# A change to a kernel

A Trainium2 kernel in raw Bass for eight cores. Each change is traced through the code before it is run; then its result is given, and at the end why.

## The inputs

From the reference program:

~~~python
kernel_name = 'mk_seq_postln_d1_jaxref_2048_fbcebd'
def setup_inputs(seed: int = 0):
    np.random.seed(seed)
    _w = jnp.asarray
    def _L0_attn_setup():
        import jax, jax.numpy as jnp
        import numpy as np
        D_MODEL = 2048
        N_HEADS = 16
        HEAD_DIM = D_MODEL // N_HEADS
        NEG_BIG = -1e+30
        key = jax.random.key(seed)
        ks = jax.random.split(key, 9)
        B, T = (2, 2048)
        s_in = 1.0 / np.sqrt(D_MODEL)
        s_hd = 1.0 / np.sqrt(D_MODEL)
        return {'q_input': jax.random.normal(ks[0], (B, T, D_MODEL), dtype=jnp.float32), 'Wq': jax.random.normal(ks[1], (D_MODEL, D_MODEL), dtype=jnp.float32) * s_in, 'bq': jnp.zeros((D_MODEL,), dtype=jnp.float32), 'Wk': jax.random.normal(ks[2], (HEAD_DIM, D_MODEL), dtype=jnp.float32) * s_in, 'bk': jnp.zeros((HEAD_DIM,), dtype=jnp.float32), 'Wv': jax.random.normal(ks[3], (HEAD_DIM, D_MODEL), dtype=jnp.float32) * s_in, 'bv': jnp.zeros((HEAD_DIM,), dtype=jnp.float32), 'Wo': jax.random.normal(ks[4], (D_MODEL, D_MODEL), dtype=jnp.float32) * s_hd, 'bo': jnp.zeros((D_MODEL,), dtype=jnp.float32)}
    _L0_attn_in = _L0_attn_setup()
    def _L0_ffn_setup():
        import jax, jax.numpy as jnp
        import numpy as np
        B, S, D, H = (4, 2048, 2048, 8192)
        def fwht(x):
            orig_shape = x.shape
            n = orig_shape[-1]
            x = x.reshape(-1, n)
            h = 1
            while h < n:
                xb = x.reshape(-1, n // (2 * h), 2, h)
                a = xb[:, :, 0, :]
                b = xb[:, :, 1, :]
                x = jnp.stack([a + b, a - b], axis=2).reshape(-1, n)
                h *= 2
            scale = jnp.asarray(1.0 / np.sqrt(n), dtype=x.dtype)
            return (x * scale).reshape(orig_shape)
        key = jax.random.key(seed)
        kx, k1, k2, k3 = jax.random.split(key, 4)
        x = jax.random.normal(kx, (B, S, D), dtype=jnp.float32)
        W1 = jax.random.normal(k1, (H, D), dtype=jnp.float32) * (1.0 / np.sqrt(D))
        W2 = jax.random.normal(k2, (D, H), dtype=jnp.float32) * (1.0 / np.sqrt(H))
        W3 = jax.random.normal(k3, (H, D), dtype=jnp.float32) * (1.0 / np.sqrt(D))
        return {'x': x, 'W1': W1, 'W2': W2, 'W3': W3}
    _L0_ffn_in = _L0_ffn_setup()
    _d = {
        "L0_attn_q_input": _L0_attn_in["q_input"],
        "L0_attn_Wq": _L0_attn_in["Wq"],
        "L0_attn_bq": _L0_attn_in["bq"],
        "L0_attn_Wk": _L0_attn_in["Wk"],
        "L0_attn_bk": _L0_attn_in["bk"],
        "L0_attn_Wv": _L0_attn_in["Wv"],
        "L0_attn_bv": _L0_attn_in["bv"],
        "L0_attn_Wo": _L0_attn_in["Wo"],
        "L0_attn_bo": _L0_attn_in["bo"],
        "L0_ffn_W1": _L0_ffn_in["W1"],
        "L0_ffn_W2": _L0_ffn_in["W2"],
        "L0_ffn_W3": _L0_ffn_in["W3"],
    }
    _x0 = _d["L0_attn_q_input"]
    _d["L0_attn_q_input"] = jax.random.normal(jax.random.fold_in(jax.random.key(seed), 1), (2, 4096, 2048), dtype=_x0.dtype)
    del _x0
    return _d
~~~

## The kernel

This version passes the check below. Parts that the changes do not touch are left out, as marked.

~~~python
import contextlib
import numpy as np
import ml_dtypes
import concourse.bass as bass
import concourse.mybir as mybir
from concourse.alu_op_type import AluOpType as ALU
from concourse.bass_utils import run_bass_kernel_spmd
F32 = mybir.dt.float32
BF16 = mybir.dt.bfloat16
F16 = mybir.dt.float16
U8 = mybir.dt.uint8
AF = mybir.ActivationFunctionType
AX = mybir.AxisListType
B, T, D, HN, HD, HF = 2, 4096, 2048, 16, 128, 8192
DC = D // 128
J = 8
NG = 4
SC = float(1.0 / np.sqrt(128.0))
FW = float(1.0 / np.sqrt(8192.0))
NEG = -1.0e30
EPS_LN = 1.0e-5
def build_program():
    nc = bass.Bass("TRN2", target_bir_lowering=False)
    XBT = nc.dram_tensor("XBT", [D, T], BF16, kind="ExternalInput")
    XW = nc.dram_tensor("XW", [128, DC * 1536], BF16, kind="ExternalInput")
    XOWN = nc.dram_tensor("XOWN", [1024, D], F32, kind="ExternalInput")
    WQH = nc.dram_tensor("WQH", [12, 128, DC * 128], BF16, kind="ExternalInput")
    WKS = nc.dram_tensor("WKS", [128, DC * 128], BF16, kind="ExternalInput")
    WVS = nc.dram_tensor("WVS", [128, DC * 128], BF16, kind="ExternalInput")
    WOS = nc.dram_tensor("WOS", [4, 128, 16 * 512], BF16, kind="ExternalInput")
    W1S = nc.dram_tensor("W1S", [64, 128, DC * 128], BF16, kind="ExternalInput")
    W3S = nc.dram_tensor("W3S", [64, 128, DC * 128], BF16, kind="ExternalInput")
    W2S = nc.dram_tensor("W2S", [4, 32, 128, 1024], BF16, kind="ExternalInput")
    BQC = nc.dram_tensor("BQC", [128, 16], F32, kind="ExternalInput")
    BKC = nc.dram_tensor("BKC", [128, 1], F32, kind="ExternalInput")
    BVR = nc.dram_tensor("BVR", [128, 128], F32, kind="ExternalInput")
    BOR = nc.dram_tensor("BOR", [128, D], F32, kind="ExternalInput")
    CONSTI = nc.dram_tensor("CONSTI", [128, 384], BF16, kind="ExternalInput")
    MASKI = nc.dram_tensor("MASKI", [128, 128], BF16, kind="ExternalInput")
    EPSI = nc.dram_tensor("EPSI", [128, 2], F32, kind="ExternalInput")
    OUT = nc.dram_tensor("OUT", [J, 128, D], F32, kind="ExternalOutput")
    HIDD = nc.dram_tensor("HIDD", [2, 128, 64, 512], BF16)
    stack = contextlib.ExitStack()
    with stack:
        ent = stack.enter_context
        def sem(name):
            return ent(nc.semaphore(name))
        GA = ent(nc.sbuf_tensor("GA", [128, 209920], U8))
        CB = ent(nc.sbuf_tensor("CB", [128, 384], BF16))
        BQ = ent(nc.sbuf_tensor("BQ", [128, 16], F32))
        BK = ent(nc.sbuf_tensor("BK", [128, 1], F32))
        BVB = ent(nc.sbuf_tensor("BVB", [128, 128], F32))
        RS = ent(nc.sbuf_tensor("RS", [128, 16], F32))
        LNS = ent(nc.sbuf_tensor("LNS", [128, 256], F32))
        EPSB = ent(nc.sbuf_tensor("EPSB", [128, 2], F32))
        PS = ent(nc.psum_tensor("PS", [128, 4096], F32))
# ... lines 57 to 77 left out
        dOUTR = sem("dOUTR")
        tK = sem("tK")
        tV = sem("tV")
        tQ = sem("tQ")
        tQK = sem("tQK")
        tAV = sem("tAV")
        tAT = sem("tAT")
        tO = sem("tO")
        tXT = sem("tXT")
        tG = sem("tG")
        tL = sem("tL")
        tP1 = sem("tP1")
        tP2 = sem("tP2")
        tP3 = sem("tP3")
        tP4 = sem("tP4")
        tP5 = sem("tP5")
        tP6 = sem("tP6")
        tP7 = sem("tP7")
        tH = sem("tH")
# ... lines 97 to 104 left out
        vRec = sem("vRec")
        vAN = sem("vAN")
        vAT = sem("vAT")
        vO = sem("vO")
        vBN = sem("vBN")
        vAggr = sem("vAggr")
        vNM = sem("vNM")
        vXT = sem("vXT")
        vT = sem("vT")
        vSW = sem("vSW")
# ... lines 115 to 123 left out
        vNM2 = sem("vNM2")
        sK = sem("sK")
        sQ = sem("sQ")
        sR7 = sem("sR7")
# ... lines 128 to 144 left out
        GB = GA.bitcast(BF16)
        GF = GA.bitcast(F32)
        GH = GA.bitcast(F16)
        def vb(off, n):
            return GB[:, off // 2: off // 2 + n]
        def vh(off, n):
            return GH[:, off // 2: off // 2 + n]
        def vf(off, n):
            return GF[:, off // 4: off // 4 + n]
        O_R = 0
        O_WO = 65536
        O_B = 131072
        O_C = 163840
        O_KT = 163840
        O_VP = 172032
        O_MASK = 180736
        O_PB = 181248
        O_PD = 187392
        O_AN = 191488
        O_BO = 197632
        O_XTM = 205824
        O_E = 196608
        O_XTB = 0
        O_WK = 49152
        O_WQ = 57344
        O_XW = 81920
        R = vf(O_R, J * D)
        kT = vb(O_KT, 4096)
        VW = 136
# ... lines 174 to 177 left out
        pdiag = [vb(O_PD + i * 1024, 512) for i in range(4)]
        attn = [vb(O_AN + i * 1024, 512) for i in range(2)]
        bo = vf(O_BO, 2048)
        x1tm = vh(O_XTM, 2048)
        qT4 = vb(O_B, DC * 1024).rearrange("p (k h x) -> p k h x", k=J, h=HN)
        attnT4 = qT4
        x1T4 = vh(O_B, DC * 1024).rearrange("p (k h x) -> p k h x", k=J, h=HN)
        woB = [vb(O_WO + i * 16384, 8192) for i in range(4)]
        hid = vb(O_WO, 64 * 512)
# ... lines 187 to 205 left out
        NHIN = 20
# ... lines 207 to 209 left out
        O_U = O_WO
# ... lines 211 to 217 left out
        IDN = CB[:, 0:128]
        H128 = CB[:, 128:256]
        NU = J * NG
        def n_exp(k, g):
            return NG * 4 * (k * (k + 1) // 2) + g * 4 * (k + 1)
        def n_full(k, g):
            return n_exp(k, g) - 4 * (k * NG + g)
        tiles = [(k, g, it) for k in range(J) for g in range(NG) for it in range(4 * (k + 1))]
        NT = len(tiles)
        def score_bank(n):
            return (0, 1, 7)[n % 3]
        def p_tile(k, g, it):
            if it < 4 * k:
                return pbuf[(n_full(k, g) + it) % 6]
            return pdiag[it - 4 * k]
        def cols(k, it):
            return max(0, it - 4 * k)
        def av_bank(u):
            return 2 + 2 * (u % 2)
        units = ([(0, 0), (1, 0), (0, 1), (1, 1)] + [(t, th) for t in range(2, 62) for th in (1, 0)]
                 + [(62, 0), (63, 0), (62, 1), (63, 1)])
        CLASSIC = (0, 1, 2, 3, 124, 125, 126, 127)
        def g_bank(n):
            return (2, 4, 0, 6)[n % 4]
        def h_bank(n):
            if n in CLASSIC:
                return g_bank(n)
            return abce(n // 2)[3 if n % 2 == 0 else 2]
        def kv_at(blk, v, i):
            t = 1 + 7 * (blk - 6) + 3 * v
            return t + (3 * i // 64 if v else 3 * i // 16)
        def o_from(k):
            return 23 + 79 * k
        def o_at(k, i):
            if k == J - 2 and i >= 48:
                return NT
            return o_from(k) + (72 if k == J - 2 else 54) * i // 64 + i // 16
        def rstd_at(k):
            return o_from(k) + 61
        def norm_at(k):
            return o_from(k) + 64
        def xt_at(k, c4):
            return o_from(k) + 67 + 2 * c4
        def turn_at(u):
            return 3 if u < 2 * NG else 5
        NP = 6
        def q_bank(h):
            return 2 * h
        def xt_slot(blk):
            return 2 if blk < 6 else blk - 6
        def xt_loads(blk):
            return blk + 1 if blk < 6 else 2
        def k_bank(blk):
            return 6 if blk >= 6 else 4 * (blk % 2) + 3
        def v_bank(blk):
            return 6 if blk >= 6 else 4 * (blk % 2)
        def abce(tau):
            return [4 * (tau % 2) + i for i in range(4)]
        def row_stats(k):
            return LNS[:, k * 32:k * 32 + 32]
        def s2_bank(i):
            return (1, 0, 7, 6)[i % 4]
        def heads(t):
            return t.rearrange("p (h x) -> p h x", h=4)
        def tensor(e):
            def mm(out, lhsT, rhs, start, stop, tp=None):
                if tp is None:
                    return e.matmul(out, lhsT, rhs, start=start, stop=stop,
                                    skip_group_check=True)
                return e.matmul(out, lhsT, rhs, start=start, stop=stop,
                                skip_group_check=True, tile_position=tp)
            def q_mm(h, c, w):
                for th in range(2):
                    m = mm(pb[q_bank(h) + th][:], w, xw3[:, c, th * 512:th * 512 + 512],
                           c == 0, c == DC - 1)
                if c == DC - 1:
                    m.then_inc(tQ, 1)
            def q_product(bank, w, x, start):
                for c in range(8):
                    m = mm(pb[bank][:], w[:, c * 128:c * 128 + 128], x(c), start and c == 0, c == 7)
                return m
            def q_pair(p):
                a, b, c, e4 = abce(p)
                w, w2 = wqh[2 * p % 6], wqh[(2 * p + 1) % 6]
                if p < 2:
                    e.wait_ge(sQ, 2 * p + 1)
                else:
                    e.wait_ge(sR7, p - 1)
                    e.wait_ge(vV, p - 1)
                    e.wait_ge(sK, p - 1)
                e.wait_ge(dWQH[2 * p % 6], 16 * (p // 3 + 1))
                if p == 0:
                    e.wait_ge(vU, 13)
                q_product(a, w[:, 0:1024], lambda i: ux1[:, i, :], True).then_inc(tP1, 1)
                e.wait_ge(vSW, 5 * p + 1)
                if p < 2:
                    e.wait_ge(vQ, 2 * p + 2)
                q_product(e4, qs4[p % 2], lambda i: xw3[:, i, 0:512], True).then_inc(tP4, 1)
                e.wait_ge(sSB, p + 1)
                e.wait_ge(vSW, 5 * p + 2)
# ... lines 318 to 332 left out
            def k_mm(blk, c):
                m = mm(pb[k_bank(blk)][:], wkB[:, c * 128:c * 128 + 128],
                       xtb[xt_slot(blk)][:, c * 512:c * 512 + 512], c == 0, c == DC - 1)
                if c == DC - 1:
                    m.then_inc(tK, 1)
            def v_mm(blk, i):
                kt, c = i // 16, i % 16
                m = mm(pb[v_bank(blk)][:, kt * 128:kt * 128 + 128],
                       xtb[xt_slot(blk)][:, c * 512 + kt * 128:c * 512 + kt * 128 + 128],
                       wvB[:, c * 128:c * 128 + 128], c == 0, c == DC - 1)
                if i == 63:
                    m.then_inc(tV, 1)
            def kv_block(blk):
                if blk == 0:
                    e.wait_ge(dWK, 16)
                    e.wait_ge(dWV, 16)
                e.wait_ge(dXTB[xt_slot(blk)], 16 * xt_loads(blk))
                e.wait_ge(sS4, blk + 1)
                for c in range(DC):
                    k_mm(blk, c)
                e.wait_ge(sR7, blk + 1)
                for i in range(64):
                    v_mm(blk, i)
# ... lines 356 to 362 left out
            def turn(u):
                e.wait_ge(vAN, u + 1)
                for j in range(4):
                    m = mm(pb[av_bank(u)][:, j * 128:j * 128 + 128],
                           attn[u % 2][:, j * 128:j * 128 + 128], IDN, True, True)
                m.then_inc(tAT, 1)
            def av(k, g, it):
                u = k * NG + g
                nn = n_exp(k, g) + it
                if it == 0 and u >= 2:
                    e.wait_ge(vAT, u - 1)
                if it == 0 and g == 0:
                    e.wait_ge(vV, k + 1)
                e.wait_ge(sE, nn + 1)
                for q in range(cols(k, it), 4):
                    o = av_bank(u) * 512 + q * 256
                    m = mm(PS[:, o:o + 129], p_tile(k, g, it)[:, q * 128:q * 128 + 128],
                           vP3[:, it, 0:129], it == 0 and q % 2 == 0, it == 4 * k + q)
                m.then_inc(tAV, 1)
            def o_mm(k, i, bank):
                oc, h = i // 16, i % 16
                if i == 0:
                    e.wait_ge(vAT, NG * (k + 1))
                if h == 0 and k == 0:
                    e.wait_ge(dWO[oc], 16)
                m = mm(pb[bank][:], attnT4[:, k, h, :],
                       woB[oc][:, h * 512:h * 512 + 512], h == 0, h == HN - 1)
                if h == HN - 1:
                    m.then_inc(tO, 1)
            def x1_turn(k, c4, bank):
                if c4 == 0:
                    e.wait_ge(vNM, k + 1)
                for ci in range(4):
                    c = c4 * 4 + ci
                    m = mm(pb[bank][:, ci * 128:ci * 128 + 128], x1tm[:, c * 128:c * 128 + 128], IDN,
                           True, True)
                m.then_inc(tXT, 1)
            def beside(nn):
                for blk in (6, 7):
                    for c in range(16):
                        if kv_at(blk, 0, c) == nn:
                            if c == 0:
                                e.wait_ge(dXTB[xt_slot(blk)], 16 * xt_loads(blk))
                                if blk == 6:
                                    e.wait_ge(sK, 6)
                                else:
                                    e.wait_ge(vV, 7)
                            k_mm(blk, c)
                    for i in range(64):
                        if kv_at(blk, 1, i) == nn:
                            if i == 0:
                                e.wait_ge(sK, blk + 1)
                            v_mm(blk, i)
                for k in range(J - 1):
                    for i in range(64):
                        if o_at(k, i) == nn:
                            if i == 0 and k == 0:
                                e.wait_ge(vV, 8)
                            elif i == 0:
                                e.wait_ge(vXT, 4 * k)
                            elif i % 16 == 0:
                                e.wait_ge(vO, 4 * k + i // 16)
                            o_mm(k, i, 6)
                    for c4 in range(4):
                        if k < J - 2 and xt_at(k, c4) == nn:
                            if c4 == 0:
                                e.wait_ge(vO, 4 * k + 4)
                            else:
                                e.wait_ge(vXT, 4 * k + c4)
                            x1_turn(k, c4, 6)
            e.wait_ge(dCB, 16)
            e.wait_ge(dMask, 16)
            e.wait_ge(vInit, 1)
            e.wait_ge(sR6, NP)
            e.wait_ge(vL2, NP)
            for k in range(J):
                for g in range(NG):
                    u = k * NG + g
                    for it in range(4 * (k + 1)):
                        nn = n_exp(k, g) + it
                        if g == 0 and it == 0:
                            e.wait_ge(sK, k + 1)
                        if nn == 2:
                            e.wait_ge(vV, 6)
                        if nn >= 3:
                            e.wait_ge(sE, nn - 2)
                        cs = slice(cols(k, it) * 32, 128)
                        m = mm(heads(pb[score_bank(nn)])[:, :, cs], kT[:, it * 128:it * 128 + 128],
                               qT4[:, k, 4 * g:4 * g + 4, cs], True, it < 4 * k)
                        if it >= 4 * k:
                            q4 = it - 4 * k
                            m = mm(heads(pb[score_bank(nn)])[:, :, q4 * 32:q4 * 32 + 32], IDN,
                                   heads(maskP), False, True)
                        m.then_inc(tQK, 1)
                        if nn >= 2:
                            av(*tiles[nn - 2])
                        if it == turn_at(u) and u > 0:
                            turn(u - 1)
                        beside(nn)
            av(*tiles[NT - 2])
            av(*tiles[NT - 1])
            beside(NT)
            turn(NU - 1)
            for i in range(64):
                oc = i // 16
                bank = (0, 1, 7, 6)[oc]
                if i == 48:
                    for c4 in range(4):
                        x1_turn(6, c4, 2 + c4)
                    e.wait_ge(vO, 28)
                o_mm(7, i, bank)
            def chain(n, w, bank):
                th = units[n][1]
                for c in range(DC):
                    m = mm(pb[bank][:], w[:, c * 128:c * 128 + 128],
                           x1T4[:, 4 * th:4 * th + 4, c, :], c == 0, c == DC - 1)
                return m
            def h128(n):
                e.wait_ge(vHM, n + 1)
                mm(pb[h_bank(n)][:], H128, hbuf[n % 2], True, True).then_inc(tH, 1)
            def classic(n):
                ci = CLASSIC.index(n)
                tau, th = units[n]
                if n < 2:
                    e.wait_ge(vXT, 16)
                    e.wait_ge(sXT, n + 1)
                elif n < 4:
                    e.wait_ge(sXT, 4)
                    e.wait_ge(vXT, 28)
                elif n == 124:
                    e.wait_ge(sHid, 122)
                elif n == 125:
                    e.wait_ge(sSil, 124)
                elif n == 126:
                    e.wait_ge(sSil, 122)
                else:
                    e.wait_ge(sHid, 124)
                e.wait_ge(dW1[tau % 3], 16 * (tau // 3 + 1))
                chain(n, w1b[tau % 3], g_bank(n)).then_inc(tG, 1)
                if n == 1:
                    e.wait_ge(vO, 32)
                    for c4 in range(4):
                        x1_turn(7, c4, (0, 1, 7, 6)[c4])
                if n == 124:
                    h128(122)
                elif n > 0:
                    h128(n - 1)
                if n < 2:
                    e.wait_ge(vXT, 25 + n)
                e.wait_ge(dW3[tau % 3], 16 * (tau // 3 + 1))
                chain(n, w3b[tau % 3], g_bank(n) + 1).then_inc(tL, 1)
                if n == 124:
                    h128(123)
            def product(bank, w, x, start):
                for c in range(8):
                    m = mm(pb[bank][:], w[:, c * 128:c * 128 + 128], x(c), start and c == 0, c == 7)
                return m
            def fast(tau):
                j = tau - 2 + NP
                a, b, c, e4 = abce(tau)
                if tau == 2:
                    e.wait_ge(sHid, 3)
                    e.wait_ge(vT, 16)
                else:
                    e.wait_ge(sSil, 2 * (tau - 2) + 1)
                e.wait_ge(dW1[tau % 3], 16 * (tau // 3 + 1))
                product(a, w1b[tau % 3][:, 0:1024], lambda i: tx1[:, :, i, :], True).then_inc(tP1, 1)
                h128(2 * tau - 2 if tau > 2 else 3)
                if tau > 2:
                    e.wait_ge(sHid, 2 * (tau - 2) + 1)
                e.wait_ge(vSW, 5 * j + 1)
                product(e4, ws4[tau % 2], lambda i: x1T4[:, 0:4, i, :], True).then_inc(tP4, 1)
                if tau > 2:
                    h128(2 * tau - 1)
# ... lines 537 to 539 left out
                e.wait_ge(vSW, 5 * j + 3)
                product(a, ws7[tau % 2], lambda i: x1T4[:, 4:8, 8 + i, :], False).then_inc(tP7, 1)
                e.wait_ge(sSC, j + 1)
                e.wait_ge(dW3[tau % 3], 16 * (tau // 3 + 1))
# ... lines 544 to 547 left out
                e.wait_ge(vSW, 5 * j + 5)
                product(b, ws6[tau % 2], lambda i: x1T4[:, 0:4, 8 + i, :], False).then_inc(tP6, 1)
            for n in range(4):
                classic(n)
# ... lines 552 to 555 left out
            def stage2(tg, mp):
                p = 32 * tg + mp
                e.wait_ge(dHin[p % NHIN], 16 * (p // NHIN + 1))
                if p == 0:
                    e.wait_ge(vHM, 127)
                    e.wait_ge(sHid, 127)
                elif p == 1:
                    e.wait_ge(vHM, 128)
                    e.wait_ge(sHid, 128)
                else:
                    e.wait_ge(sH2, p - 1)
                    e.wait_ge(vH2, p - 1)
                for a in range(2):
                    b = s2_bank(2 * p + a) * 512
                    for j in range(2):
                        m = mm(PS[64 * j:64 * j + 64, b:b + 512],
                               CB[64 * a:64 * a + 64, 256 + 64 * a:320 + 64 * a],
                               hin[p % NHIN][64 * a:64 * a + 64, j * 512:j * 512 + 512],
                               True, True, (64 * a, 64 * j))
                    m.then_inc(tS2, 1)
            def down(ps_, m, tt):
                tg, pair = ps_ // 4, 32 * ps_ + m // 2
                if ps_ % 4 == 0 and tt == 0:
                    i = 64 * tg + m
                    if i % 2 == 0:
# ... lines 581 to 625 left out
        def vector(e):
            e.memset(vP3[:, :, 128:129], 1.0).then_inc(vInit, 1)
            def q_out(h):
                e.wait_ge(tQ, h + 1)
                e.tensor_scalar_add(qT4[:, 4:8, h, :], heads(pb[q_bank(h) + 1]),
                                    BQ[:, h:h + 1]).then_inc(vQ, 1)
            def v_out(blk):
                e.wait_ge(tV, blk + 1)
                e.tensor_add(vP3[:, 4 * blk:4 * blk + 4, 0:128], heads(pb[v_bank(blk)]),
                             BVB[:].unsqueeze(1).to_broadcast([128, 4, 128])).then_inc(vV, 1)
            def wq_loaded(p):
                e.wait_ge(dWQH[2 * p % 6], 16 * (p // 3 + 1))
                e.wait_ge(dWQH[(2 * p + 1) % 6], 16 * (p // 3 + 1))
                if p >= 2:
                    e.wait_ge(tP6, p - 1)
            def wq_sum(p, i):
# ... lines 642 to 648 left out
                elif i == 2:
                    m = e.tensor_add(qs7[q], a11, a12)
                elif i == 3:
                    m = e.tensor_add(qs5[q], a21, a22)
                else:
                    m = e.tensor_add(qs6[q], a12, a22)
                m.then_inc(vSW, 1)
            def x_sum(c, i):
# ... lines 657 to 659 left out
                if i == 1:
                    e.wait_ge(dXW[8 + c], 16)
                    e.wait_ge(dXW[9 + c], 16)
                    m = e.tensor_sub(t1, b12, b22)
                elif i == 5:
                    m = e.tensor_sub(t5, b11, b12)
                elif i == 2:
                    e.wait_ge(vU, 2 * c + 1)
                    m = e.tensor_sub(t2, b11, t1)
                else:
                    e.wait_ge(vU, 2 * c + 3)
                    m = e.tensor_sub(t3, t2, b21)
                m.then_inc(vU, 1)
            def q_pair(p):
                a, b, c, e4 = abce(p)
                h = 4 + 2 * p
                if p < NP - 1:
                    wq_loaded(p + 1)
                    for i in range(5):
                        wq_sum(p + 1, i)
                e.wait_ge(sS4, p + 1)
                e.wait_ge(tP3, p + 1)
                e.tensor_sub(qT4[:, 0:4, h + 1, :], heads(r4s), heads(pb[b])).then_inc(vL1, 1)
                e.wait_ge(tP5, p + 1)
                e.tensor_sub(qT4[:, 4:8, h + 1, :], heads(r4s), heads(pb[c])).then_inc(vL2, 1)
# ... lines 685 to 707 left out
            def divide(u):
                ps = PS[:, av_bank(u) * 512:av_bank(u) * 512 + 1024].rearrange("p (h x) -> p h x", h=4)
                rs = RS[:, (u % 2) * 8:(u % 2) * 8 + 4]
                rec = RS[:, (u % 2) * 8 + 4:(u % 2) * 8 + 8]
                e.wait_ge(tAV, n_exp(*divmod(u + 1, NG)))
                e.tensor_scalar_add(rs, ps[:, :, 128], 1e-30).then_inc(vSum, 1)
                e.wait_ge(vSum, u + 1)
                e.reciprocal(rec, rs).then_inc(vRec, 1)
                e.wait_ge(vRec, u + 1)
                if u >= 2:
                    e.wait_ge(tAT, u - 1)
                e.tensor_mul(heads(attn[u % 2]), ps[:, :, 0:128],
                             rec.unsqueeze(2).to_broadcast([128, 4, 128])).then_inc(vAN, 1)
            def turned(u):
                k, g = u // NG, u % NG
                e.wait_ge(tAT, u + 1)
                e.tensor_copy(attnT4[:, k, 4 * g:4 * g + 4, :].rearrange("p h (q x) -> p h q x", q=4),
                              pb[av_bank(u)].rearrange("p (q h x) -> p h q x", q=4, h=4)).then_inc(vAT, 1)
            def o_out(k, oc, bank):
                r = R[:, k * 2048 + oc * 512:k * 2048 + oc * 512 + 512]
                st = row_stats(k)
                if oc == 0:
                    e.wait_ge(pBO, k + 1)
                e.wait_ge(tO, 4 * k + oc + 1)
                e.tensor_add(r, pb[bank][:], r).then_inc(vO, 1)
                e.wait_ge(vO, 4 * k + oc + 1)
                e.bn_stats(st[:, oc * 6:oc * 6 + 6], r).then_inc(vBN, 1)
                if oc == 3:
                    e.wait_ge(vBN, 4 * k + 4)
                    e.bn_aggr(st[:, 24:26], st[:, 0:24]).then_inc(vAggr, 1)
            def norm(k):
                st = row_stats(k)
                e.wait_ge(sRs, k + 1)
                e.wait_ge(tXT, 4 * k)
                e.tensor_scalar(x1tm, R[:, k * 2048:k * 2048 + 2048], st[:, 24:25], st[:, 27:28],
                                op0=ALU.subtract, op1=ALU.mult).then_inc(vNM, 1)
            def x1_turned(k, c4, bank):
                e.wait_ge(tXT, 4 * k + c4 + 1)
                e.tensor_copy(x1T4[:, k, c4 * 4:c4 * 4 + 4, :], heads(pb[bank])).then_inc(vXT, 1)
            def beside(nn):
                for blk in (6, 7):
                    if kv_at(blk, 1, 63) == nn:
                        v_out(blk)
                for k in range(J - 1):
                    for oc in range(4):
                        if o_at(k, 16 * oc + 15) == nn:
                            o_out(k, oc, 6)
                    if k < J - 2 and norm_at(k) == nn:
                        norm(k)
                    for c4 in range(4):
                        if k < J - 2 and xt_at(k, c4) == nn:
                            x1_turned(k, c4, 6)
            for k in range(J):
                for g in range(NG):
                    u = k * NG + g
                    for it in range(4 * (k + 1)):
                        nn = n_exp(k, g) + it
                        if it == 1 and u > 0:
                            divide(u - 1)
                        if it == turn_at(u) and u > 0:
                            turned(u - 1)
                        beside(nn)
            divide(NU - 1)
            turned(NU - 1)
            o_out(6, 3, 6)
            norm(6)
            for oc in range(3):
                o_out(7, oc, (0, 1, 7, 6)[oc])
            for c4 in (1, 3):
                x1_turned(6, c4, 2 + c4)
            o_out(7, 3, 6)
            norm(7)
            def hidden(n, lin):
                if n >= 2:
                    e.wait_ge(tH, n - 1)
                e.wait_ge(sSil, n + 1)
                e.tensor_mul(hbuf[n % 2], silu[n % 2], lin).then_inc(vHM, 1)
            def classic(n):
                e.wait_ge(tL, CLASSIC.index(n) + 1)
                hidden(n, pb[g_bank(n) + 1][:])
            def x_sums(k):
                b11, b21 = x1T4[:, k, 0:8, :], x1T4[:, k, 8:16, :]
                b12, b22 = x1T4[:, 4 + k, 0:8, :], x1T4[:, 4 + k, 8:16, :]
                e.tensor_sub(tx1[:, k], b12, b22).then_inc(vT, 1)
                e.tensor_sub(tx5[:, k], b11, b12).then_inc(vT, 1)
                e.wait_ge(vT, 4 * k + 1)
                e.tensor_sub(tx2[:, k], b11, tx1[:, k]).then_inc(vT, 1)
                e.wait_ge(vT, 4 * k + 3)
                e.tensor_sub(tx3[:, k], tx2[:, k], b21).then_inc(vT, 1)
            def w_sums(tau):
                p = tau % 2
                a11, a12 = w1b[tau % 3][:, 0:1024], w1b[tau % 3][:, 1024:2048]
                a21, a22 = w3b[tau % 3][:, 0:1024], w3b[tau % 3][:, 1024:2048]
                e.wait_ge(dW1[tau % 3], 16 * (tau // 3 + 1))
                e.wait_ge(dW3[tau % 3], 16 * (tau // 3 + 1))
                if tau >= 4:
                    e.wait_ge(tP6, NP + tau - 3)
                e.tensor_add(ws4[p], a11, a21).then_inc(vSW, 1)
                e.tensor_sub(ws2[p], a11, a22).then_inc(vSW, 1)
                e.tensor_add(ws7[p], a11, a12).then_inc(vSW, 1)
                e.tensor_add(ws5[p], a21, a22).then_inc(vSW, 1)
                e.tensor_add(ws6[p], a12, a22).then_inc(vSW, 1)
# ... lines 810 to 822 left out
            def norm_rows(k):
                st = row_stats(k)
                r = R[:, k * 2048:k * 2048 + 2048]
                e.wait_ge(pBO, k + 1)
                e.tensor_scalar(r, r, st[:, 24:25], st[:, 27:28],
                                op0=ALU.subtract, op1=ALU.mult).then_inc(vNR, 1)
            classic(0)
            x_sums(0)
            x_sums(1)
            for c4 in (1, 3):
                x1_turned(7, c4, (0, 1, 7, 6)[c4])
            e.wait_ge(sXT, 2)
            e.wait_ge(vXT, 26)
            x_sums(2)
            classic(1)
            e.wait_ge(sXT, 4)
            e.wait_ge(vXT, 28)
            x_sums(3)
            w_sums(2)
            classic(2)
            norm_rows(6)
            norm_rows(7)
            classic(3)
            for tau in range(2, 62):
                fast(tau)
            for n in range(124, 128):
                classic(n)
            def s2_out(i):
                m = i % 64
                e.wait_ge(tS2, i + 1)
                e.tensor_copy(hid[:, m * 512:m * 512 + 512], pb[s2_bank(i)][:]).then_inc(vH2, 1)
            def quarter(ps_, tt):
                k, dq = 4 * (ps_ // 4) + tt, ps_ % 4
                if tt < 3:
                    e.wait_ge(tDend, 3 * ps_ + tt + 1)
                else:
                    e.wait_ge(tW2, 32 * (ps_ + 1))
                r = R[:, k * 2048 + dq * 512:k * 2048 + dq * 512 + 512]
                if k < 6:
                    e.wait_ge(pNM, k + 1)
                else:
                    e.wait_ge(vNR, k - 5)
                e.tensor_add(r, pb[2 + tt][:], r).then_inc(vD, 1)
                e.wait_ge(vD, 4 * ps_ + tt + 1)
                e.bn_stats(row_stats(k)[:, dq * 6:dq * 6 + 6], r).then_inc(vBN2, 1)
            def normalise(k):
                st = row_stats(k)
                x = R[:, k * 2048 + 1024:k * 2048 + 2048]
                e.wait_ge(vBN2, 16 * (k // 4) + 12 + k % 4 + 1)
                e.bn_aggr(st[:, 24:26], st[:, 0:24]).then_inc(vAggr2, 1)
                e.wait_ge(sRs2, k + 1)
                e.wait_ge(vAggr2, k + 1)
                e.tensor_scalar(st[:, 28:29], st[:, 24:25], st[:, 27:28], -1.0,
                                op0=ALU.mult, op1=ALU.mult).then_inc(vNB2, 1)
                e.tensor_scalar(x, x, st[:, 24:25], st[:, 27:28],
                                op0=ALU.subtract, op1=ALU.mult).then_inc(vNM2, 1)
# ... lines 879 to 896 left out
        def scalar(e):
            def q_out(h):
                e.wait_ge(tQ, h + 1)
                e.activation(qT4[:, 0:4, h, :], heads(pb[q_bank(h)]), AF.Identity,
                             bias=BQ[:, h:h + 1]).then_inc(sQ, 1)
            def k_out(blk):
                e.wait_ge(tK, blk + 1)
                e.activation(kT[:, blk * 512:blk * 512 + 512], pb[k_bank(blk)][:], AF.Identity,
                             bias=BK[:]).then_inc(sK, 1)
            def q_pair(p):
                a, b, c, e4 = abce(p)
# ... lines 908 to 930 left out
            for p in range(NP):
                q_pair(p)
                k_out(p)
            full = [n_exp(k, g) + it for k in range(J) for g in range(NG) for it in range(4 * k)]
            def full_at(f):
                return full[f]
            def rstd(k):
                st = row_stats(k)
                e.wait_ge(vAggr, k + 1)
                e.activation(st[:, 26:27], st[:, 25:26], AF.Ln, bias=EPSB[:, 1:2]).then_inc(sLn, 1)
                e.wait_ge(sLn, k + 1)
                e.activation(st[:, 27:28], st[:, 26:27], AF.Exp, scale=-0.5).then_inc(sRs, 1)
            def x1_turned(k, c4, bank):
                e.wait_ge(tXT, 4 * k + c4 + 1)
                e.copy(x1T4[:, k, c4 * 4:c4 * 4 + 4, :], heads(pb[bank])).then_inc(sXT, 1)
            e.wait_ge(vInit, 1)
            e.wait_ge(dEPS, 16)
            for k in range(J):
                for g in range(NG):
                    u = k * NG + g
                    for it in range(4 * (k + 1)):
                        nn = n_exp(k, g) + it
                        e.wait_ge(tQK, nn + 1)
                        if it >= 4 * k:
                            if u >= 1:
                                e.wait_ge(tAV, n_exp(k, g) - 4 + it - 4 * k + 1)
                        else:
                            f = n_full(k, g) + it
                            if f >= 6:
                                e.wait_ge(tAV, full_at(f - 6) + 1)
                        q4 = cols(k, it)
                        e.activation(p_tile(k, g, it).rearrange("p (q h x) -> p h q x", q=4, h=4)[:, :, q4:4, :],
                                     pb[score_bank(nn)].rearrange("p (h q x) -> p h q x", q=4, h=4)[:, :, q4:4, :],
                                     AF.Exp, scale=SC).then_inc(sE, 1)
                        for blk in (6, 7):
                            if kv_at(blk, 0, 15) == nn:
                                k_out(blk)
                        for kn in range(J - 2):
                            if rstd_at(kn) == nn:
                                rstd(kn)
            rstd(6)
            for c4 in (0, 2):
                x1_turned(6, c4, 2 + c4)
            rstd(7)
            def hid_out(n):
                e.wait_ge(tH, n + 1)
                if n >= 4:
                    e.wait_ge(dHst[n % 4], 16 * (n // 4))
                e.activation(hst[n % 4], pb[h_bank(n)][:], AF.Identity,
                             scale=FW if n in CLASSIC else -FW).then_inc(sHid, 1)
            def gate(n, bank):
                if n >= 2:
                    e.wait_ge(vHM, n - 1)
                e.activation(silu[n % 2], pb[bank][:], AF.Silu).then_inc(sSil, 1)
            def classic(n):
                e.wait_ge(tG, CLASSIC.index(n) + 1)
                gate(n, g_bank(n))
                if n == 1:
                    for c4 in (0, 2):
                        x1_turned(7, c4, (0, 1, 7, 6)[c4])
                if n == 124:
                    hid_out(122)
                    hid_out(123)
                elif n > 0:
                    hid_out(n - 1)
            def fast(tau):
# ... lines 997 to 1001 left out
                e.copy(pb[b][:], pb[a][:]).then_inc(sSB, 1)
                hid_out(2 * tau - 2 if tau > 2 else 3)
                e.wait_ge(tP4, j + 1)
                e.wait_ge(vL2, j)
# ... lines 1006 to 1020 left out
            def s2_out(i):
                m = i % 64
                e.wait_ge(tS2, i + 1)
                e.copy(hid[:, m * 512:m * 512 + 512], pb[s2_bank(i)][:]).then_inc(sH2, 1)
            def normalise(k):
                st = row_stats(k)
                x = R[:, k * 2048:k * 2048 + 1024]
                e.wait_ge(vAggr2, k + 1)
                e.activation(st[:, 26:27], st[:, 25:26], AF.Ln, bias=EPSB[:, 1:2]).then_inc(sLn2, 1)
                e.wait_ge(sLn2, k + 1)
                e.activation(st[:, 27:28], st[:, 26:27], AF.Exp, scale=-0.5).then_inc(sRs2, 1)
                e.wait_ge(sRs2, k + 1)
                e.wait_ge(vNB2, k + 1)
                e.activation(x, x, AF.Identity, bias=st[:, 28:29],
                             scale=st[:, 27:28]).then_inc(sNM2, 1)
# ... lines 1036 to 1043 left out
        def gpsimd(e):
# ... lines 1045 to 1051 left out
            for h in range(12):
                if h >= 6:
                    e.wait_ge(vSW, 5 * (h // 2 - 2))
                    e.wait_ge(tP3 if h % 2 else tP1, h // 2 - 2)
                e.dma_start(wqh[h % 6], WQH[h]).then_inc(dWQH[h % 6], 16)
            e.wait_ge(tP6, NP)
# ... lines 1058 to 1060 left out
            def bias(k):
                r = R[:, k * 2048:k * 2048 + 2048]
                e.wait_ge(dR[min(k, 2)], 16 if k < 2 else 96)
                e.tensor_add(r, r, bo).then_inc(pBO, 1)
            def norm(k):
                st = row_stats(k)
                r = R[:, k * 2048:k * 2048 + 2048]
                e.wait_ge(vNM, k + 1)
                e.tensor_scalar(r, r, st[:, 24:25], st[:, 27:28],
                                op0=ALU.subtract, op1=ALU.mult).then_inc(pNM, 1)
            bias(0)
            bias(1)
            for k in range(6):
                norm(k)
                if k < 3:
                    bias(2 * k + 2)
                    bias(2 * k + 3)
            e.wait_ge(tAV, NT)
            e.wait_ge(pBO, 8)
            for tau in range(3):
                e.dma_start(w1b[tau], W1S[tau]).then_inc(dW1[tau], 16)
                e.dma_start(w3b[tau], W3S[tau]).then_inc(dW3[tau], 16)
            for tau in range(3, 64):
# ... lines 1084 to 1089 left out
                if tau < 5:
                    e.wait_ge(tL, tau)
                else:
                    e.wait_ge(tP3, NP + tau - 4)
                e.dma_start(w3b[tau % 3], W3S[tau]).then_inc(dW3[tau % 3], 16)
            e.wait_ge(pBO, 8)
            for i in range(64):
                tg, mp = i // 32, i % 32
                if i == 0:
                    for sl in range(4):
                        e.wait_ge(dHst[sl], 16 * (32 if sl < 2 else 31))
                if i == 4:
                    e.wait_ge(tL, 8)
# ... lines 1103 to 1118 left out
        def sync(e):
# ... lines 1120 to 1123 left out
            def xt_load(blk, c, n):
                src = XBT.rearrange("(c p) s -> p c s", p=128)[:, c:c + n, blk * 512:blk * 512 + 512]
                e.dma_start(xtb[xt_slot(blk)].rearrange("p (c s) -> p c s", c=16)[:, c:c + n, :], src
                            ).then_inc(dXTB[xt_slot(blk)], 16)
# ... lines 1128 to 1140 left out
            def r_load(k):
                e.dma_start(R[:, k * 2048:k * 2048 + 2048],
                            XOWN[k * 128:k * 128 + 128, :]).then_inc(dR[min(k, 2)], 16)
            e.dma_start(woB[0], WOS[0]).then_inc(dWO[0], 16)
            e.wait_ge(tV, 6)
            r_load(0)
            e.dma_start(woB[1], WOS[1]).then_inc(dWO[1], 16)
            r_load(1)
            e.dma_start(woB[2], WOS[2]).then_inc(dWO[2], 16)
            e.dma_start(woB[3], WOS[3]).then_inc(dWO[3], 16)
            e.wait_ge(tV, 8)
            for k in range(2, 8):
                r_load(k)
            def w2_load(pair):
                dq, mp = (pair // 32) % 4, pair % 32
                e.dma_start(w2b[pair % NW2], W2S[dq, mp]).then_inc(dW2[pair % NW2], 16)
            for n in range(128):
                tau, th = units[n]
                e.wait_ge(sHid, n + 1)
                e.dma_start(HIDD[th, :, tau], hst[n % 4]).then_inc(dHst[n % 4], 16)
                if n == 96:
                    for pair in range(5):
                        w2_load(pair)
# ... lines 1164 to 1181 left out
def _host_inputs(inputs):
# ... lines 1183 to 1195 left out
    C = np.ascontiguousarray
    bfc = ml_dtypes.bfloat16
    WQS = C(Wq[:512].reshape(512, 16, 128).transpose(2, 1, 0)).astype(bfc)
    WQH = C(Wq[512:].reshape(12, 128, 16, 128).transpose(0, 3, 2, 1)).reshape(12, 128, 2048).astype(bfc)
    WOS = C(Wo.reshape(4, 512, 16, 128).transpose(0, 3, 2, 1)).reshape(4, 128, 16 * 512).astype(bfc)
    WKS = C(Wk.reshape(128, 16, 128).transpose(2, 1, 0)).reshape(128, 16 * 128).astype(bfc)
    WVS = C(Wv.reshape(128, 16, 128).transpose(2, 1, 0)).reshape(128, 16 * 128).astype(bfc)
# ... lines 1203 to 1210 left out
    CONST = np.zeros((128, 384), dtype=bf)
    CONST[:, 0:128] = np.eye(128, dtype=bf)
    def hadamard(n):
        M = np.array([[1.0]], dtype=np.float32)
        while M.shape[0] < n:
            M = np.block([[M, M], [M, -M]])
        return M
# ... lines 1218 to 1224 left out
    for core in range(8):
# ... lines 1226 to 1233 left out
        maskP = np.tile(np.where(sp >= r * 32 + tp, NEG, 0.0).astype(f32), (1, 4)).astype(bf)
# ... lines 1235 to 1243 left out
def kernel(**inputs):
    in_maps = _host_inputs(inputs)
    nc = build_program()
    res = run_bass_kernel_spmd(nc, in_maps, core_ids=list(range(8)))
    out = np.empty((B, T, D), dtype=np.float32)
    for core in range(8):
        b, r = core // 4, core % 4
        o = np.asarray(res.results[core]["OUT"])
        out[b].reshape(8, 4, 4, 32, D)[:, :, r] = o.reshape(8, 4, 32, D)
    return out
~~~

## The check

Each version is built for the chip and then run in the instruction-level simulator with its race detector on. The run must end, and the outputs must be finite and agree with the reference within bounds. A version can fail by a data race, a semaphore race, a deadlock, NaN or inf, wrong values, a read of memory that it has not written, or a refusal by the build. The simulator fills memory that was never written with NaN and refuses most reads of bytes that still belong to an earlier tile.

## Change 1, to the kernel above

~~~diff
--- before.py
+++ after.py
@@ -84,6 +84,8 @@
         tAT = sem("tAT")
         tO = sem("tO")
         tXT = sem("tXT")
+        dAT = [sem("dAT%d" % i) for i in range(2)]
+        dXT = sem("dXT")
         tG = sem("tG")
         tL = sem("tL")
         tP1 = sem("tP1")
@@ -244,7 +246,7 @@
                 return g_bank(n)
             return abce(n // 2)[3 if n % 2 == 0 else 2]
         def kv_at(blk, v, i):
-            t = 1 + 7 * (blk - 6) + 3 * v
+            t = 8 + 7 * (blk - 6) + 3 * v
             return t + (3 * i // 64 if v else 3 * i // 16)
         def o_from(k):
             return 23 + 79 * k
@@ -256,10 +258,14 @@
             return o_from(k) + 61
         def norm_at(k):
             return o_from(k) + 64
-        def xt_at(k, c4):
-            return o_from(k) + 67 + 2 * c4
+        def by_dma(u):
+            return 8 <= u < NU - 1
+        def turns(u):
+            return u + 1 if u < 8 else 9
+        def moved(u):
+            return 64 * ((u - 8) // 2 + 1)
         def turn_at(u):
-            return 3 if u < 2 * NG else 5
+            return 3 if u < NG else 6
         NP = 6
         def q_bank(h):
             return 2 * h
@@ -370,7 +376,10 @@
                 u = k * NG + g
                 nn = n_exp(k, g) + it
                 if it == 0 and u >= 2:
-                    e.wait_ge(vAT, u - 1)
+                    if by_dma(u - 2):
+                        e.wait_ge(vAN, u - 1)
+                    else:
+                        e.wait_ge(vAT, turns(u - 2))
                 if it == 0 and g == 0:
                     e.wait_ge(vV, k + 1)
                 e.wait_ge(sE, nn + 1)
@@ -382,7 +391,15 @@
             def o_mm(k, i, bank):
                 oc, h = i // 16, i % 16
                 if i == 0:
-                    e.wait_ge(vAT, NG * (k + 1))
+                    if k < 2:
+                        e.wait_ge(vAT, NG * (k + 1))
+                    elif k < 7:
+                        e.wait_ge(dAT[0], moved(NG * k + 2))
+                        e.wait_ge(dAT[1], moved(NG * k + 3))
+                    else:
+                        e.wait_ge(dAT[0], moved(30))
+                        e.wait_ge(dAT[1], moved(29))
+                        e.wait_ge(vAT, 9)
                 if h == 0 and k == 0:
                     e.wait_ge(dWO[oc], 16)
                 m = mm(pb[bank][:], attnT4[:, k, h, :],
@@ -418,18 +435,9 @@
                         if o_at(k, i) == nn:
                             if i == 0 and k == 0:
                                 e.wait_ge(vV, 8)
-                            elif i == 0:
-                                e.wait_ge(vXT, 4 * k)
                             elif i % 16 == 0:
                                 e.wait_ge(vO, 4 * k + i // 16)
                             o_mm(k, i, 6)
-                    for c4 in range(4):
-                        if k < J - 2 and xt_at(k, c4) == nn:
-                            if c4 == 0:
-                                e.wait_ge(vO, 4 * k + 4)
-                            else:
-                                e.wait_ge(vXT, 4 * k + c4)
-                            x1_turn(k, c4, 6)
             e.wait_ge(dCB, 16)
             e.wait_ge(dMask, 16)
             e.wait_ge(vInit, 1)
@@ -444,6 +452,7 @@
                             e.wait_ge(sK, k + 1)
                         if nn == 2:
                             e.wait_ge(vV, 6)
+                            e.wait_ge(sK, 6)
                         if nn >= 3:
                             e.wait_ge(sE, nn - 2)
                         cs = slice(cols(k, it) * 32, 128)
@@ -454,13 +463,13 @@
                             m = mm(heads(pb[score_bank(nn)])[:, :, q4 * 32:q4 * 32 + 32], IDN,
                                    heads(maskP), False, True)
                         m.then_inc(tQK, 1)
-                        if nn >= 2:
-                            av(*tiles[nn - 2])
-                        if it == turn_at(u) and u > 0:
+                        if nn >= 3:
+                            av(*tiles[nn - 3])
+                        if it == turn_at(u) and u > 0 and not by_dma(u - 1):
                             turn(u - 1)
                         beside(nn)
-            av(*tiles[NT - 2])
-            av(*tiles[NT - 1])
+            for t in range(NT - 3, NT):
+                av(*tiles[t])
             beside(NT)
             turn(NU - 1)
             for i in range(64):
@@ -484,11 +493,11 @@
                 ci = CLASSIC.index(n)
                 tau, th = units[n]
                 if n < 2:
-                    e.wait_ge(vXT, 16)
+                    e.wait_ge(dXT, 16 * 6)
                     e.wait_ge(sXT, n + 1)
                 elif n < 4:
                     e.wait_ge(sXT, 4)
-                    e.wait_ge(vXT, 28)
+                    e.wait_ge(vXT, 4)
                 elif n == 124:
                     e.wait_ge(sHid, 122)
                 elif n == 125:
@@ -508,7 +517,7 @@
                 elif n > 0:
                     h128(n - 1)
                 if n < 2:
-                    e.wait_ge(vXT, 25 + n)
+                    e.wait_ge(vXT, 1 + n)
                 e.wait_ge(dW3[tau % 3], 16 * (tau // 3 + 1))
                 chain(n, w3b[tau % 3], g_bank(n) + 1).then_inc(tL, 1)
                 if n == 124:
@@ -715,12 +724,15 @@
                 e.reciprocal(rec, rs).then_inc(vRec, 1)
                 e.wait_ge(vRec, u + 1)
                 if u >= 2:
-                    e.wait_ge(tAT, u - 1)
+                    if by_dma(u - 2):
+                        e.wait_ge(dAT[u % 2], moved(u - 2))
+                    else:
+                        e.wait_ge(tAT, turns(u - 2))
                 e.tensor_mul(heads(attn[u % 2]), ps[:, :, 0:128],
                              rec.unsqueeze(2).to_broadcast([128, 4, 128])).then_inc(vAN, 1)
             def turned(u):
                 k, g = u // NG, u % NG
-                e.wait_ge(tAT, u + 1)
+                e.wait_ge(tAT, turns(u))
                 e.tensor_copy(attnT4[:, k, 4 * g:4 * g + 4, :].rearrange("p h (q x) -> p h q x", q=4),
                               pb[av_bank(u)].rearrange("p (q h x) -> p h q x", q=4, h=4)).then_inc(vAT, 1)
             def o_out(k, oc, bank):
@@ -738,11 +750,14 @@
             def norm(k):
                 st = row_stats(k)
                 e.wait_ge(sRs, k + 1)
-                e.wait_ge(tXT, 4 * k)
+                if k == 7:
+                    e.wait_ge(tXT, 4)
+                else:
+                    e.wait_ge(dXT, 16 * k)
                 e.tensor_scalar(x1tm, R[:, k * 2048:k * 2048 + 2048], st[:, 24:25], st[:, 27:28],
                                 op0=ALU.subtract, op1=ALU.mult).then_inc(vNM, 1)
             def x1_turned(k, c4, bank):
-                e.wait_ge(tXT, 4 * k + c4 + 1)
+                e.wait_ge(tXT, 4 * (k - 6) + c4 + 1)
                 e.tensor_copy(x1T4[:, k, c4 * 4:c4 * 4 + 4, :], heads(pb[bank])).then_inc(vXT, 1)
             def beside(nn):
                 for blk in (6, 7):
@@ -754,17 +769,14 @@
                             o_out(k, oc, 6)
                     if k < J - 2 and norm_at(k) == nn:
                         norm(k)
-                    for c4 in range(4):
-                        if k < J - 2 and xt_at(k, c4) == nn:
-                            x1_turned(k, c4, 6)
             for k in range(J):
                 for g in range(NG):
                     u = k * NG + g
                     for it in range(4 * (k + 1)):
                         nn = n_exp(k, g) + it
-                        if it == 1 and u > 0:
+                        if it == 2 and u > 0:
                             divide(u - 1)
-                        if it == turn_at(u) and u > 0:
+                        if it == turn_at(u) and u > 0 and not by_dma(u - 1):
                             turned(u - 1)
                         beside(nn)
             divide(NU - 1)
@@ -832,11 +844,12 @@
             for c4 in (1, 3):
                 x1_turned(7, c4, (0, 1, 7, 6)[c4])
             e.wait_ge(sXT, 2)
-            e.wait_ge(vXT, 26)
+            e.wait_ge(dXT, 16 * 6)
+            e.wait_ge(vXT, 2)
             x_sums(2)
             classic(1)
             e.wait_ge(sXT, 4)
-            e.wait_ge(vXT, 28)
+            e.wait_ge(vXT, 4)
             x_sums(3)
             w_sums(2)
             classic(2)
@@ -941,7 +954,7 @@
                 e.wait_ge(sLn, k + 1)
                 e.activation(st[:, 27:28], st[:, 26:27], AF.Exp, scale=-0.5).then_inc(sRs, 1)
             def x1_turned(k, c4, bank):
-                e.wait_ge(tXT, 4 * k + c4 + 1)
+                e.wait_ge(tXT, 4 * (k - 6) + c4 + 1)
                 e.copy(x1T4[:, k, c4 * 4:c4 * 4 + 4, :], heads(pb[bank])).then_inc(sXT, 1)
             e.wait_ge(vInit, 1)
             e.wait_ge(dEPS, 16)
@@ -1151,6 +1164,18 @@
             e.wait_ge(tV, 8)
             for k in range(2, 8):
                 r_load(k)
+            def x1_move(k):
+                e.wait_ge(vNM, k + 1)
+                e.dma_start(x1T4[:, k], x1tm, transpose=True).then_inc(dXT, 16)
+            for u in range(8, NU - 1):
+                for k in range(6):
+                    if n_exp(*divmod(u, NG)) < norm_at(k) + 2 <= n_exp(*divmod(u + 1, NG)):
+                        x1_move(k)
+                k, g = u // NG, u % NG
+                e.wait_ge(vAN, u + 1)
+                for h in range(4):
+                    e.dma_start(attnT4[:, k, 4 * g + h, :].rearrange("p (q x) -> p q x", q=4),
+                                attn[u % 2][32 * h:32 * h + 32, :], transpose=True).then_inc(dAT[u % 2], 16)
             def w2_load(pair):
                 dq, mp = (pair // 32) % 4, pair % 32
                 e.dma_start(w2b[pair % NW2], W2S[dq, mp]).then_inc(dW2[pair % NW2], 16)
~~~

### Trace

1. The diff, hunk by hunk.
- New semaphores `dAT[0..1]`, `dXT`.
- `kv_at` starts at 8 instead of 1 (k/v blocks 6 and 7, bank 6).
- `xt_at` is removed; `by_dma`, `turns`, `moved` are added; `turn_at` becomes 3 or 6.
- `av` waits on `vAN` or `vAT`; `o_mm` waits on `vAT` or `dAT`.
- Tensor `beside` loses the `vXT` wait and the `x1_turn` calls; `nn == 2` gains `sK >= 6`; AV lag goes from 2 to 3.
- `classic`, `norm`, `x1_turned` and `x_sums` waits are renumbered for `tXT`, `vXT`, `dXT`.
- `divide` moves to `it == 2`, with `dAT` or `tAT` waits.
- Sync gains `x1_move` (2-byte transpose of `x1tm`) and four attention transposes per unit, u = 8..30.

2. Score banks and the longer lag. `score_bank` cycles 0, 1, 7 and QK nn waits `sE >= nn - 2`, so exp nn-3 has read its bank. With lag 3, AV nn-3 waits `sE >= nn - 2`, the same value. P tiles: full tile f waits `tAV >= full_at(f-6) + 1`. Exp nn needs QK nn, and QK nn follows AV nn-4 on the tensor queue. For a diagonal tile the wait is `n_exp(k,g) - 4 + j + 1`, the preceding unit's same diagonal tile, which is AV nn-4 at j. This is issued after QK nn-1, so no cycle. In unit 0 the diagonal tiles are the first users. For full tiles, at k = 1 g = 0, f = 0..3 are free; f = 6 is g = 1, it = 2, needing full_at(0) = 16; nn = 26. Closed.

3. Does the diagonal mask still accumulate? QK starts with `True`, then `False` over the same bank; unchanged.

4. Divide at `it == 2`. `divide(u-1)` waits `tAV >= n_exp(u)`. AV n_exp(u)-1 issues at tensor step n_exp(u)+2, after QK of it = 2. Vector at it 2 needs tensor step it 2, which needs `sE` only. For u < 4, `turn_at` is 3: at it = 3 tensor does QK, then AV it = 0 of unit u, then `turn(u-1)`, which waits `vAN >= u`. Divide u-1 depends on AVs up to it = 2. No cycle. For u ≥ 4 it is 6; units with k = 1 have 8 tiles, so it 6 exists.

5. Which units turn on PE? `by_dma(u-1)` is true for u = 9..31, so u = 1..8 turn units 0..7, and the tail turns 31. `turns(7) = 8`, `turns(31) = 9`. `tAT` reaches 9 and `vAT` 9. `o_mm(0)` waits `vAT >= 4`, `o_mm(1)` waits 8, `o_mm(7)` waits 9.

6. Bank reuse in `av`. For u = 2, AV it = 0 issues at tensor step it = 3 of u = 2 and waits `vAT >= turns(0) = 1`. Turn 0 issued in unit 1. For u = 9: `turns(7) = 8`, and turn 7 issued at unit 8 it = 6. For u = 10: `by_dma(8)`, wait `vAN >= 9`, which follows the divide read of the bank pair. For k = 0 at u = 2: AV step at it = 3, then `turn(1)` in the same step. Fine. Unit 31's turn writes bank 4 after `vAN >= 32`.
Unit 31's AV waits `vAN >= 30`. Closed.

7. Attention slots. `divide(u)` writes `attn[u % 2]`; u = 9 waits `turns(7)`, u = 10 waits `dAT[0] >= moved(8) = 64`. Four DMAs of 16 give 64 per unit. Unit 30 is even: `moved(30) = 64*12 = 768`; units 8,10,..,30 number 12. Unit 29: `moved = 64*11 = 704`; 9..29 number 11. `divide(31)` waits `moved(29)`. `o_mm(k)` for k = 2 needs units 8..11: `moved(10)` = 128, `moved(11)` = 128. For k = 6: 26, 27. All cumulative. Could another increment satisfy a wait early? Unit 10's DMAs start only after `vAN >= 11`, and divide 10 waits `dAT[0] >= 64`, so unit 8's are complete first. Closed.

8. Attention layout. The PE turn took `attn[:, j*128 + h*32 + x]`: partition is the AV output row, and the score P tile is reordered to `(q h x)`, so the AV output for q has partition h*32+x, columns d. Turn j gives out[d, j*128 + h*32 + x], and `turned` reads `(q h x) -> h q x` into `attnT4[d, k, 4g+h, q*32+x]`. The DMA for h takes partitions 32h..32h+31 with 512 columns q*128+d, into out[d, q, x]. A transpose of [32, 512] blocked into 128-column chunks gives exactly destination [128, q, x]. For `x1_move`, [128, 2048] goes to `x1T4[:, k]` = [128, 16, 128]: column c*128+p to (p, c, token), matching `x1_turn`. Is the blocked reading legal? The Trainium skill's DMA page requires a 2-byte dtype, partition dim a multiple of 16, SBUF destination and 32-byte alignment. 32 and 128 partitions qualify; x runs are 64 bytes; O_B and O_AN are multiples of 32. `x1T4` and `x1tm` are both fp16. The skill does not give the 3-D destination form.

9. Two transposing streams? All are on sync, one HWDGE stream, as the DMA page allows. Other transposes: none in the printed parts.

10. Does x1 overwrite attention data? `x1T4` and `attnT4` share O_B at block k. `x1_move(k)` waits `vNM >= k+1`, norm k follows `vO` through all four o_out, hence all O matmuls k. The qT4 data of block k was read by QK long before. For attention, writes to `attnT4[:, k, 4g..]` replace Q of unit (k, g) after `vAN >= u+1`, which follows its AVs, exps and QKs. Closed.

11. `x1tm` reuse: norm k waits `dXT >= 16*k`; norm 6 waits 96; norm 7 waits `tXT >= 4`, turn of k = 6. `O_XTM` = 205824 to 209920. `O_E` = 196608 overlaps and is used late, for buffers defined in lines left out. Can norm(0)'s GpSimd read be affected? It uses R, not x1tm. Closed.

12. Sync placement. `x1_move(k)` is inserted in unit u where `n_exp(u) < norm_at(k)+2 <= n_exp(u+1)`. norm_at(0) = 87, key 89; n_exp for u = 8..11: 48, 60, 72, 84; u = 12: 96. So u = 11. norm_at: 166, 245, 324, 403, 482; keys 168, 247, 326, 405, 484. k = 3 starts at 96 by 16: 160 < 168 <= 160 gives... k = 4 starts at 160 by 20: 160,180, so u = 16. 247: k = 5 starts at 240 by 24, u = 20. 326: 312,336, u = 23. 405: k = 6 starts at 336 by 28: 392,420, u = 26. 484: k = 7 starts at 448 by 32: 480,512, u = 29. Six moves, all counted: `dXT` 96.

13. Deadlock by sync order? In unit u, `x1_move` waits norm at step key-2, then the unit's attention, whose divide is at step n_exp(u+1)+2. Norm k is issued at norm_at(k), before that divide. Take u = 16: norm(1) at 166, divide(15) at 162. Norm 1 needs `dXT >= 16`, from u = 11. Norm 1 needs o_out(1), needing `o_mm(1)` from step 102. Norm(2) at 245 with `o_mm(2)` from 181: waits units 10, 11; divide(11) at 98. `o_mm(3)` from 260 needs unit 15, divide at 162; sync's unit 15 has no move. `o_mm(4)` from 339 needs unit 19, divide 242: sync before it has only u = 16. `o_mm(5)` from 418: unit 23, divide 338, preceded by move 3 (norm at 324). `o_mm(6)` from 497: unit 27, divide 450, preceded by move 4 (403). Does vector block on the moves? divide(18) waits unit 16's transposes, which follow norm(1) at 166, earlier. divide(31) needs 29, move 5 from norm 5 at 482. No cycle.

14. Bank 6 with `beside`. Removed `vXT >= 4*k` before o_mm(k, 0): bank 6 last read by o_out(k-1, 3). Which wait remains? It is `e.wait_ge(vO, 4 * k + i // 16)`, which at i = 0 now waits for `o_out(k-1, 3)`; the QK of the same step orders it too: it waits `sE >= nn - 2`, and `rstd_at(k-1)` is o_from(k-1)+61. For k = 2, scalar runs `rstd(1)` after exp 163, waiting `vAggr >= 2`, which follows `o_out(1, 3)`. QK 181 needs exp 178, later on that queue. The same 79-step spacing holds for k = 1..6, with rstd 0..5 all in the loop. Closed.

15. Blocks 6 and 7 now run at K 8..10, V 11..13, K 15..17, V 18..20. `o_mm(0, 0)` at 23 waits `vV >= 8`, and `vAT >= 4` comes from `turned(3)` at 22. `kv_at(7,1,63)` is 20. The added `sK >= 6` at nn = 2 replaces the earlier step-1 wait: block 5's K sits in bank 7, which QK 2 writes.

16. Tail counts. `vXT` now gets k = 6 c4 1, 3 (1, 2) and k = 7 c4 1, 3 (3, 4); `sXT` is unchanged at 1..4. `classic(0)` writes banks 2 and 3: `sXT >= 1`, `vXT >= 1`. `classic(1)` writes 4 and 5: `sXT >= 2`, `vXT >= 2`. `classic(2)` needs 4 and 4. Vector `x_sums(0)` reads DMA-written blocks 0 and 4: `norm(6)` earlier on vector waited `dXT >= 96`. `norm(7)`'s `tXT >= 4` matches four turns of k = 6.

17. Left out: parts of sync, gpsimd and fast, so other uses of the renumbered semaphores there are not decided here.

18. No race or cycle is found. The riskiest access is the O product's overwrite of bank 6 without a `vXT` wait; `e.wait_ge(vO, 4 * k + i // 16)` closes it, and so does `rstd` before the exps that `e.wait_ge(sE, nn - 2)` needs. The blocked transpose form is the remaining doubt. The forecast is that the version passes.

Verdict before the run: it passes the check (chance of passing: 77 in 100).

### Result

The version passed the check. It also gave the right result on a Trainium2 chip.

## Why change 1 passed

A near version failed with a data race:

~~~text
PsumBankConflict: PSUM bank conflict (core 0): PE WRITE(PS) and the earlier Activation READ(PS) both use PSUM bank 7, partitions 0-31, and nothing orders them: the earlier instruction is Activation instruction #40 and engine PE is only synchronized with Activation instructions through #39.
Prior Instruction I-17504 : ACT Activation out=[dt.bfloat16@GA_set+84480:[[104960, 128], [1, 512]]] in=[dt.float32@PS_set+3584:[[4096, 128], [1, 512]], dt.float32@BK_set:[[1, 128], [1, 1]], 1, 0] func=ActivationFunctionType.Identity  update:S[sK]++1
[cut]
~~~

From that version to this one:

~~~diff
--- before.py
+++ after.py
@@ -453,4 +453,5 @@
                         if nn == 2:
                             e.wait_ge(vV, 6)
+                            e.wait_ge(sK, 6)
                         if nn >= 3:
                             e.wait_ge(sE, nn - 2)
~~~

The place where the near version broke was PSUM bank 7 at the third score product. `k_bank(5)` is 4 * (5 % 2) + 3 = 7, and `score_bank(2)` is 7. So QK 2 overwrites the bank that scalar's `k_out(5)` reads.

The passing kernel before this change was protected indirectly. `kv_at(6, 0, 0)` was 1, so `beside(1)` ran `e.wait_ge(sK, 6)` on the tensor queue before QK 2. The new `kv_at` starts at 8 and carries that wait past QK 2. The other waits do not cover it: `e.wait_ge(sK, k + 1)` asks only for 1 at nn = 0, and `e.wait_ge(vV, 6)` covers vector's V output. The `sE` wait starts at nn = 3.

The near version differs only in lacking `e.wait_ge(sK, 6)` under `nn == 2`. Its message names the pair: a PE write and an Activation read of bank 7. The read starts at PS+3584 = 7 * 512 and writes GA+84480 = 163840/2 + 5 * 512, which is block 5 of `kT`, with `sK` incremented. The added line orders them.

The rule comes from the message and from the Trainium skill's PSUM page: two engines on one bank and quadrant must be ordered. That page gives a collision as a chip error; no run of the near version on a chip is shown.

The trace in hindsight. Step 15 decided it: it found that the added `sK >= 6` replaces the step-1 wait that moved, with block 5's K in bank 7. The last step nevertheless ranked bank 6 as riskiest; the near version's failure was in bank 7.

Step 2, "which is AV nn-4 at j", is false except at k = 0: the wait is met by AV nn - 4 - 4k, so it still closes.

Step 8, "The PE turn took `attn[:, j*128 + h*32 + x]`", is false: turn j takes `attn[:, j * 128:j * 128 + 128]`, whose columns are d, and h*32+x is the partition; the output layout that the step then gives is right.

Step 12, "160 < 168 <= 160", is false: n_exp(4, 1) is 180, and u = 16 stands.

Step 13, "sync before it has only u = 16", is false: u = 11 also carries a move before unit 19; the order still holds.

The result settles step 8's open doubt, the blocked transpose destination, in simulator and on chip. Step 17 left the unprinted lines undecided.

To carry over. When work placed beside a loop is moved to a later step, list the waits that move with it and check whether any of them also guarded another write to a reused PSUM bank, here QK 2 on bank 7.
